# A change to a kernel

A Trainium2 kernel in raw Bass. Each change is traced through the code before it is run; then its result is given, and at the end why.

## The kernel

This version passes the check below. Parts that the changes do not touch are left out, as marked.

~~~python
from contextlib import ExitStack
import concourse.bass as bass
from concourse import mybir
F32 = mybir.dt.float32
F16 = mybir.dt.float16
BF16 = mybir.dt.bfloat16
U32 = mybir.dt.uint32
ACT = mybir.ActivationFunctionType
ALU = mybir.AluOpType
AX = mybir.AxisListType.X
P = 128
N = 64
T = 64
D = 256
KB = D // P
TOK = N * T
# ... lines 17 to 21 left out
CT = 4
CC = CT * N
NC = T // CT
HS = 64.0
WS = 256.0
NH = 16
CAP = N // NH
DH = 64
NT = TOK // P
INNER = 1024
# ... lines 32 to 37 left out
NVEC = 50
NCON = 220
def build(nc, a, out):
    with ExitStack() as ctx:
# ... lines 42 to 45 left out
        res = sb("res", [P, KB, TOK])
        h1 = sb("h1", [P, KB, T + 1, N])
        h2 = sb("h2", [P, KB, T, N])
        area_w = sb("area_w", [P, 3 * KB * G4])
        area_h = sb("area_h", [P, 4 * KB * G4], F16)
        area_x = sb("area_x", [P, 4 * CT * G4 * N // P])
        area_s = sb("area_s", [P, 7 * KB * D + 3584])
        def view(area, at, *shape):
            n = 1
            for x in shape:
                n *= x
            v = area[:, at:at + n]
            if len(shape) == 1:
                return v
            names = "abcde"[:len(shape)]
            return v.rearrange(f"p ({' '.join(names)}) -> p {' '.join(names)}",
                               **{m: x for m, x in zip(names[:-1], shape)})
# ... lines 63 to 100 left out
        vec = sb("vec", [P, NVEC])
# ... lines 102 to 106 left out
        cmask, inhalf, offhalf = con[:, 200:204], con[:, 204:206], con[:, 206:208]
        pmagic, nmagic = con[:, 208:209], con[:, 209:210]
        pround, nround = con[:, 210:211], con[:, 211:212]
        own_time = con[:, 212:220]
# ... lines 111 to 136 left out
        bank = [ctx.enter_context(nc.psum_tensor(f"bank{j}", [P, 512], F32)) for j in range(8)]
        ld = {k: sem(f"loaded_{k}") for k in ("small", "wd", "w0", "w1", "wx0", "wx1", "wh0", "wh1")}
        ldg = [sem(f"loaded_group{g}") for g in range(NG)]
        S = {}
        def sg(name):
            if name not in S:
                S[name] = sem(name)
            return S[name]
# ... lines 145 to 151 left out
        BO, LNG, LNB, B3, ALPHA, BQ, BK = 24, 26, 28, 30, 32, 34, 42
# ... lines 153 to 219 left out
        def l0_dve(dve):
# ... lines 221 to 238 left out
            def add_row(g):
                for j in range(KB):
# ... lines 241 to 243 left out
                    dve.tensor_tensor(ypre[:, j, :].rearrange("p (t n) -> p t n", n=GN),
                                      bank[3 + 3 * j][:].rearrange("p (t n) -> p t n", n=GN),
                                      cb[:, j, g * GN:(g + 1) * GN].unsqueeze(1).to_broadcast([P, T, GN]),
                                      ALU.add).then_inc(sg("y_added"), 1)
# ... lines 248 to 290 left out
        def l0_act(act):
            act.preload_act_table(ACT.Gelu)
            sums = [2]
            def junk_free():
                act.wait_ge(sg("abs"), sums[0])
# ... lines 296 to 310 left out
            def beside(g):
                if g == 0:
                    act.wait_ge(sg("init"), 7)
                    act.activation(muabs[:, 0:4], vec[:, MUR:MUR + 4], ACT.Abs).then_inc(sg("abs"), 1)
# ... lines 315 to 358 left out
        def mix_bound(dve):
            dve.wait_ge(sg("abs"), 2)
            dve.tensor_tensor(bcol, muabs[:, 0:4], muabs[:, 4:8], ALU.add).then_inc(sg("bound"), 1)
            dve.wait_ge(sg("bound"), 1)
            dve.tensor_reduce(one(bd, MU), bcol, AX, ALU.max).then_inc(sg("bound"), 1)
        def key_bound(dve):
# ... lines 365 to 367 left out
            dve.tensor_reduce(one(bd, KQ), kbound, AX, ALU.max).then_inc(sg("bound"), 1)
            dve.tensor_tensor(kbsq, kbound, kbound, ALU.mult).then_inc(sg("bound"), 1)
        def sum_bounds(dve):
            dve.wait_ge(sg("bound_ps"), 2)
            dve.tensor_reduce(one(bd, VB), bank[7][:, 2:4], AX, ALU.max).then_inc(sg("bound"), 1)
            dve.wait_ge(sg("abs"), ABS_ALL)
            dve.tensor_reduce(one(bd, X1), xsum, AX, ALU.add).then_inc(sg("bound"), 1)
            dve.wait_ge(sg("bound"), 7)
            dve.tensor_scalar(one(bd, X1), one(bd, X1), 1.0, None, ALU.add).then_inc(sg("bound"), 1)
# ... lines 377 to 424 left out
        def split_high(act, name, p):
# ... lines 426 to 428 left out
            act.activation(hi, raw_, ACT.Identity, scale=s).then_inc(sg("split_hi"), 1)
        def split_low(dve, name, p):
            dve.wait_ge(sg("split_hi"), split_at(name, p))
            raw_, hi, lo, s = piece(name, p)
            dve.scalar_tensor_tensor(lo, raw_, s, hi, ALU.mult, ALU.subtract).then_inc(sg("split_lo"), 1)
        def f_high(act, j):
            act.activation(fwh[:, j], wsm[:, 4 + j], ACT.Identity, scale=s_fw[j]).then_inc(sg("split_hi"), 1)
# ... lines 436 to 439 left out
        def bias_tile(dve, l):
            for b0, b1, half in ((0, 2, 1), (2, 4, 0), (4, 8, 1)):
                dve.tensor_scalar(biasp[l][:, b0:b1, :], vec[:, GB[l] + b0:GB[l] + b1].unsqueeze(2)
                                  .to_broadcast([P, b1 - b0, N]), s_bias[half][l], None, ALU.mult)\
                   .then_inc(sg("bias"), 1)
# ... lines 445 to 449 left out
        def seed(act, l):
            def put(s):
                act.copy(gbank(l, s)[:], biasp[l].rearrange("p b n -> p (b n)")).then_inc(sg(f"seed{l}"), 1)
            return put
        def first_seeds(act, l):
            act.wait_ge(sg("bias"), 3 * l + 3)
# ... lines 456 to 458 left out
        def state_high(act):
            act.wait_ge(sg("bound"), SCALES)
            for l in range(2):
                act.activation(shi[l][:], cond[:], ACT.Identity, scale=s_cond).then_inc(sg("split_hi"), 1)
# ... lines 463 to 508 left out
        def wave_pe(pe):
# ... lines 510 to 516 left out
            def x_part(l, c, s):
                t = CT * c + s
                pe.wait_ge(sg(f"seed{l}"), t + 1)
                if s == 0:
                    pe.wait_ge(sg(("x1_split", "x2_split")[l]), c + 1)
# ... lines 522 to 578 left out
        def wave_act(act):
# ... lines 580 to 589 left out
            def tanh_cell(l, c, s):
                t = CT * c + s
                act.wait_ge(sg(f"cell{l}"), t + 1)
                act.activation(tc[l][:], cel[l][:], ACT.Tanh, scale=0.5).then_inc(sg(f"tanhC{l}"), 1)
# ... lines 594 to 605 left out
            def key_square(c):
# ... lines 607 to 609 left out
                act.copy(flat3(ksh[:, 0]), flat3(ksq)).then_inc(sg("f_high"), 1)
            def inner(q, s, l):
                st = stages(q)
                f = st["F"]
                if f is not None:
                    if (s, l) == (0, 0):
                        mix_high("k", f)
                    if (s, l) == (1, 0):
                        act.wait_ge(sg("f_done"), 3 * f + F_AT["k"])
                        act.activation(flat3(kact), bank[1][:], ACT.Relu, scale=s_relu).then_inc(sg("k_relu"), 1)
# ... lines 620 to 622 left out
                    if (s, l) == (2, 0):
                        act.wait_ge(sg("f_done"), 3 * f + F_AT["r"])
                        act.activation(flat3(rg), bank[0][:], ACT.Tanh, scale=s_rt).then_inc(sg("r_tanh"), 1)
# ... lines 626 to 655 left out
        def wave_dve(dve):
            def x_low(l, c):
                high, split = (("x1_high", "x1_split"), ("x2_high", "x2_split"))[l]
                dve.wait_ge(sg(high), c + 1)
                dve.scalar_tensor_tensor(buf((xs, x2s)[l], c, 1), tokens(c), s_x[l], buf((xs, x2s)[l], c, 0),
                                         ALU.mult, ALU.subtract).then_inc(sg(split), 1)
            def cell(l, c, s):
# ... lines 663 to 665 left out
                dve.scalar_tensor_tensor(mi[l], g[:, 0:2, :], 1.0, g[:, 2:4, :], ALU.add, ALU.mult)\
                   .then_inc(sg(f"own{l}"), 1)
                dve.wait_ge(sg(f"tanhB{l}"), t + 1)
                dve.scalar_tensor_tensor(mf[l], g[:, 4:6, :], 1.0, cel[l][:], ALU.add, ALU.mult)\
                   .then_inc(sg(f"own{l}"), 1)
                dve.wait_ge(sg(f"own{l}"), 2 * t + 2)
                dve.scalar_tensor_tensor(cel[l][:], mf[l], 0.5, mi[l], ALU.mult, ALU.add)\
                   .then_inc(sg(f"cell{l}"), 1)
            def state(l, c, s):
# ... lines 675 to 679 left out
                dve.scalar_tensor_tensor(ht, g[:, 6:8, :].rearrange("p k (a n) -> p k a n", a=1), 1.0, as4(tc[l]),
                                         ALU.add, ALU.mult).then_inc(sg(f"state{l}"), 1)
# ... lines 682 to 688 left out
            def difference(c):
                if not first(c):
                    dve.wait_ge(sg("state0"), CT * (c + 1))
                dve.tensor_tensor(dms.rearrange("p k (t n) -> p k t n", n=N), h1[:, :, bass.ds(CT * c + 1, CT), :],
                                  h1[:, :, bass.ds(CT * c, CT), :], ALU.subtract).then_inc(sg("diff"), 1)
            def mix(name, c, k):
# ... lines 695 to 697 left out
                dve.scalar_tensor_tensor(xmix[j][:, k, :], dms[:, k, :], vec[:, m + k:m + k + 1],
                                         step_tokens(k, CT * c), ALU.mult, ALU.add).then_inc(sg("mixed"), 1)
            def mix_low(name, c):
                j = "rk".index(name)
                dve.wait_ge(sg("f_high"), 3 * c + F_AT[name])
                dve.scalar_tensor_tensor(flat3(xmh[:, j, 1]), flat3(xmix[j]), s_mix, flat3(xmh[:, j, 0]),
                                         ALU.mult, ALU.subtract).then_inc(sg("f_low"), 1)
# ... lines 705 to 713 left out
            def residual(c):
                dve.wait_ge(sg("v_gated"), c + 1)
                dve.scalar_tensor_tensor(tokens(c), vg, s_v, tokens(c), ALU.mult, ALU.add).then_inc(sg("x2_done"), 1)
# ... lines 717 to 769 left out
        htok = h1[:].rearrange("p k t n -> p (k t n)")[:, 0:NT * D].rearrange("p (u d) -> p u d", d=D)
        wqkv = view(area_w, 0, NH, KB, 3 * DH)
        wo = area_h[:].bitcast(F32)[:, 0:NH // 2 * D].rearrange("p (m d) -> p m d", m=NH // 2)
        hgt = view(area_x, 0, KB, NT * P)
        aot = hgt
        gtb = view(area_s, 0, NT, 2, N)
        prep = view(area_s, 4096, NT, NH, CAP)
        bv = view(area_s, 4096, NH // 2, 2, DH)
        HG = NH // 4
# ... lines 779 to 787 stand in the diff
        area_q = h2[:].rearrange("p k t n -> p (k t n)")
        qk = view(area_q, 0, NH // 2, 2, NT * P // NH)
        vt = view(area_q, 4096, NH // 2, 2, 2, DH)
        gbt = [view(area_q, 6144 + 256 * j, 2, P) for j in range(4)]
        avt = view(area_q, 6144, NH // 2, NT * P // NH)
        aok = [view(area_q, 6144 + D * j, D) for j in range(4)]
# ... lines 794 to 817 left out
        def back(dve, g):
            dve.wait_ge(sg("yn_t"), g + 1)
            for k in range(KB):
                o = res[:, k, CC * g:CC * (g + 1)]
                dve.scalar_tensor_tensor(o, bank[TURN_BANK[g]][:, k * CC:(k + 1) * CC], vec[:, LNG + k:LNG + k + 1], o,
                                         ALU.mult, ALU.add).then_inc(sg("x3_done"), 1)
        def z_high(act, g):
            act.wait_ge(sg("x3_done"), KB * (g + 1))
            z = slice(CC * g, CC * (g + 1))
            act.activation(zsp[:, 0, :, z], res[:, :, z], ACT.Identity, scale=s_z).then_inc(sg("z_hi"), 1)
# ... lines 828 to 835 left out
        NP_ = NH // 2
        def l2_loads(sp):
            sp.wait_ge(sg("x_parts1"), NC)
            sp.dma_start(wqkv, a["wqkv"]).then_inc(sg("ld_wqkv"), 16)
            sp.wait_ge(sg("gates1"), T)
            sp.dma_start(wo, a["wo"]).then_inc(sg("ld_wo"), 16)
            sp.wait_ge(sg("pt_done"), NT // 2)
# ... lines 843 to 856 left out
        def chosen_turn(pe, d):
            if d < 2:
                pe.wait_ge(sg("tanhB0"), T)
            else:
                pe.wait_ge(sg("topk"), 1 + 25 * (d - 2) + 16)
            pe.wait_ge(sg("prep"), d + 1)
            for t in range(4):
                q = 4 * d + t
                pe.transpose(bank[4 + d % 2][:, t * P:(t + 1) * P], prep[:, 2 * q:2 * q + 2], ident)\
# ... lines 866 to 872 stand in the diff
            b4 = bank[3][:, 0:8 * NH].rearrange("p (i h) -> p i h", h=NH)
# ... lines 874 to 889 stand in the diff
            dve.memset(f8, -1000.0).then_inc(sg("topk"), 1)
        def vals(u):
# ... lines 892 to 915 stand in the diff
                   .then_inc(sg("dv"), 1)
# ... lines 917 to 932 stand in the diff
            else:
                pe.wait_ge(sg("k_relu"), NC)
                pe.wait_ge(sg("v_gated"), NC)
            if g + 1 > NC - 2:
# ... lines 937 to 943 left out
        def turn_copy(act, g):
            if g == 0:
                act.wait_ge(sg("mixed"), 2 * KB * NC)
            act.wait_ge(sg("htok_t"), g + 1)
            act.mul(htok[:, 2 * g:2 * g + 2, :].rearrange("p u d -> p (u d)"), bank[g % 3][:], 0.5)\
               .then_inc(sg("htok"), 1)
        def l2_pe(pe):
# ... lines 951 to 955 left out
            for g in range(NT // 2):
                if g == 0:
                    pe.wait_ge(sg("htok"), NT // 2)
# ... lines 959 to 965 left out
                mm.then_inc(sg("gb_turned"), 1)
                if g >= 1:
                    gather(pe, g - 1)
# ... lines 969 to 975 stand in the diff
            score_products(pe, 0)
# ... lines 977 to 999 stand in the diff
                        pe.wait_ge(sg("aok"), u - 3)
                    for k in range(KB):
                        mm = pe.transpose(bank[4 + u % 4][:, k * P:(k + 1) * P], aot[:, k, u * P:(u + 1) * P], ident)
# ... lines 1003 to 1007 left out
                        pe.wait_ge(sg("y"), v - 3)
                    pe.matmul(bank[v % 4][:, 0:D], gtb[:, v], aok[v % 4], start=True, stop=True)\
                      .then_inc(sg("y_ps"), 1)
# ... lines 1011 to 1017 stand in the diff
            for x in range(2):
                for j in range(2):
                    h = 2 * m + j
# ... lines 1021 to 1025 left out
            if m >= 4 and m % 2 == 0:
                pe.wait_ge(sg("vt"), m // 2 - 1)
            for hf in range(2):
                for j in range(2):
                    h = 2 * m + j
                    for s in range(2):
                        for k in range(KB):
                            mm = pe.matmul(bank[2 + m // 2 % 2][64 * s:64 * s + 64,
                                                               256 * (m % 2) + 128 * hf + 64 * j:][:, 0:DH],
                                           chosen_tokens(k, h, 128 * hf + 64 * s, 64), wqkv[:, h, k, 2 * DH:3 * DH],
                                           start=(k == 0), stop=(k == KB - 1))
# ... lines 1037 to 1043 stand in the diff
            if G:
                pe.wait_ge(sg("pblk"), 1)
            for hf in range(2):
                for m in range(HG):
                    for r in range(4):
                        for j in range(2):
                            e = slice(P * hf + 32 * r, P * hf + 32 * r + 32)
                            at = 32 * (HG * hf + m)
# ... lines 1052 to 1055 left out
        def scores_turned(pe, G):
            pe.wait_ge(sg("att"), 4 * G + 4)
            for hf in range(2):
                mm = pe.transpose(bank[0][0:32, P * hf:P * hf + P],
                                  att[G][:, 2 * HG * hf:2 * HG * (hf + 1)].rearrange("p a c -> p (a c)"), ident)
            mm.then_inc(sg("att_t"), 1)
        def weights_turned(pe, G):
            pe.wait_ge(sg("pt"), 5 * G + 5)
            for hf in range(2):
# ... lines 1065 to 1072 stand in the diff
                    for j in range(2):
                        for r in range(4):
                            e = slice(32 * r, 32 * r + 32)
                            at = 256 * G + 32 * (2 * m + hf)
                            mm = pe.matmul(bank[4 + r][64 * j:64 * j + 64, at:at + 32], vt[e, HG * G + m, hf, j, :],
                                           pblk[G][e, pair_block(G, hf, m, j)].rearrange("p t c -> p (t c)"),
                                           start=True, stop=True)
# ... lines 1080 to 1093 stand in the diff
                        mm = pe.matmul(out_bank(m, j)[64 * s:64 * s + 64, 256 * k:256 * k + 256],
                                       wo[64 * j:64 * j + 64, m, k * P + 64 * s:k * P + 64 * s + 64],
                                       avt[64 * j:64 * j + 64, m], start=True, stop=True)
            mm.then_inc(sg("ao_ps"), 1)
        def gather(pe, g):
            pe.wait_ge(sg("gb_copied"), g + 1)
            if g >= 2:
# ... lines 1101 to 1109 stand in the diff
                turn_copy(act, g)
            expo(act, 3)
            for g in range(EARLY_TURN + 4, NT // 2):
                turn_copy(act, g)
            for g in range(NT // 2):
# ... lines 1115 to 1141 stand in the diff
                    act.wait_ge(sg("y_ps"), u - 3)
                act.copy(aok[u % 4], bank[4 + u % 4][:, 0:D]).then_inc(sg("aok"), 1)
                if u in (1, 4, 7):
# ... lines 1145 to 1151 left out
            act.wait_ge(sg("moments"), 2 * NT + 3)
            for g in range(FIRST):
                normed(act, g)
# ... lines 1155 to 1160 stand in the diff
            act.activation(qk[:, m, 1], bank[4 + m % 4][:, 256:512], ACT.Identity, bias=vec[:, BK + m:BK + m + 1])\
               .then_inc(sg("qk_act"), 1)
        def projected_dve(dve, m):
            dve.wait_ge(sg("qk_ps"), m + 1)
            dve.tensor_scalar(qk[:, m, 0], bank[4 + m % 4][:, 0:256], vec[:, BQ + m:BQ + m + 1], None, ALU.add)
            dve.tensor_scalar(qk[:, m, 1], bank[4 + m % 4][:, 256:512], vec[:, BK + m:BK + m + 1], None, ALU.add)\
               .then_inc(sg("qk_dve"), 1)
        def values(dve, a_):
            if a_ == 0:
                dve.wait_ge(sg("ld_bv"), 16)
            dve.wait_ge(sg("v_ps"), a_ + 1)
            dve.tensor_tensor(vt[:, 2 * a_:2 * a_ + 2], bank[2 + a_ % 2][:].rearrange("p (m f j d) -> p m f j d", m=2, f=2, j=2),
                              bv[:, 2 * a_:2 * a_ + 2].unsqueeze(2).to_broadcast([P, 2, 2, 2, DH]), ALU.add)\
# ... lines 1174 to 1192 stand in the diff
            dve.tensor_reduce(amax[G], o.rearrange("p t c -> p c t"), AX, ALU.max).then_inc(sg("pt"), 1)
            dve.wait_ge(sg("pt"), 5 * G + 1)
            dve.tensor_tensor(pt[G][0:32].rearrange("p (t c) -> p t c", c=CAP), o,
                              amax[G].unsqueeze(1).to_broadcast([32, N, CAP]), ALU.subtract).then_inc(sg("pt"), 1)
        def expo_scores(act, G):
            act.wait_ge(sg("pt"), 5 * G + 2)
            act.activation(pt[G][0:32], pt[G][0:32], ACT.Exp, scale=DH ** -0.5).then_inc(sg("act_out"), 1)
        def weights(dve, G):
            dve.wait_ge(sg("act_out"), 5 + G)
            e = pt[G][0:32].rearrange("p (t c) -> p t c", c=CAP)
            dve.tensor_reduce(asum[G], e.rearrange("p t c -> p c t"), AX, ALU.add).then_inc(sg("pt"), 1)
            dve.wait_ge(sg("pt"), 5 * G + 3)
            dve.reciprocal(arec[G], asum[G]).then_inc(sg("pt"), 1)
            dve.wait_ge(sg("pt"), 5 * G + 4)
# ... lines 1207 to 1216 stand in the diff
        def weighted_copy(act, G, r):
            act.wait_ge(sg("av_ps"), G + 1)
            o, i = weighted_to(G, r)
            act.copy(o, i).then_inc(sg("avt_act"), 1)
        def weighted_copy_dve(dve, G, r):
# ... lines 1222 to 1239 stand in the diff
            largest_probs(dve, 2)
            soft(dve, 3)
            indices(dve, 2)
            chosen(dve, 2)
# ... lines 1244 to 1252 stand in the diff
            projected_dve(dve, 3)
# ... lines 1254 to 1278 stand in the diff
                if u == 11:
                    quant_weights(dve)
                if u in (16, 19, 22):
                    quant_clip(dve, (u - 16) // 3)
                dve.wait_ge(sg("y_ps"), u + 1)
                dve.tensor_tensor(htok[:, u], bank[u % 4][:, 0:D], htok[:, u], ALU.add).then_inc(sg("y"), 1)
                if u >= 1:
                    dve.wait_ge(sg("y"), u)
                    dve.bn_stats(stats[:, u - 1], htok[:, u - 1]).then_inc(sg("moments"), 1)
            dve.wait_ge(sg("y"), NT)
            dve.bn_stats(stats[:, NT - 1], htok[:, NT - 1]).then_inc(sg("moments"), 1)
# ... lines 1290 to 1293 left out
            dve.tensor_scalar(rstd, mv[:, :, 1], EPS_LN, None, ALU.add).then_inc(sg("moments"), 1)
# ... lines 1295 to 1298 left out
            dve.wait_ge(sg("res_b"), KB)
            for g in range(FIRST):
                back(dve, g)
# ... lines 1302 to 1311 stand in the diff
        tg3, gz, hl, pre4 = (view(area_x, 512 + 128 * j, KB, N) for j in range(4))
        def narrow(dt, area, at, words, *shape):
            return view(area, at, words).bitcast(dt).rearrange("p (a b) -> p a b", b=shape[-1])\
                if len(shape) == 2 else view(area, at, words).bitcast(dt)
        shi3, slo3 = narrow(F16, area_x, 1024, 64, KB, N), narrow(F16, area_x, 1088, 64, KB, N)
# ... lines 1317 to 1322 left out
        gsc, usc = view(area_x, 1856, 2), view(area_x, 1858, 2)
        sg_ = [view(area_x, 2048 + 512 * j, 512) for j in range(2)]
        u2 = [view(area_x, 3072 + 1024 * j, INNER) for j in range(2)]
        aq = [view(area_x, 5120 + 1024 * j, INNER) for j in range(2)]
        aqt = [narrow(BF16, area_s, 4608 + 512 * j, 512, IB, P) for j in range(2)]
# ... lines 1328 to 1336 stand in the diff
        wsum, winv, wscale = wst[:, 0:3], wst[:, 3:6], wst[:, 6:9]
        winvo, ceps, c127 = (wst[:, j:j + 1] for j in (9, 10, 11))
        ginv = wst[:, 12:13]
        bias3 = [narrow(F16, area_s, 4096 + 64 * j, 64, KB, N) for j in range(2)]
        wzhi, wzlo = (narrow(F16, area_s, 5632 + 256 * j, 256, KB, D) for j in range(2))
        zsp = half_words(area_q, 0, 2 * KB * TOK // 2, 2, KB, TOK)
# ... lines 1343 to 1345 left out
        leakt = cond2
        bankh = [bank[j][:].bitcast(F16) for j in range(8)]
        def l3_loads(sp):
# ... lines 1349 to 1355 stand in the diff
            with sp.Fori(0, NT // 2) as c:
                sp.wait_ge(sg("x4"), 2 * c + 2)
                sp.dma_start(out[:, :, bass.ds(c * 2 * P, 2 * P)], res[:, :, bass.ds(c * 2 * P, 2 * P)])\
                  .then_inc(sg("stored"), 16)
            sp.wait_ge(sg("stored"), 16 * (NT // 2))
        def w3_prepare(dve):
            dve.wait_ge(sg("ld_w3"), 32)
            for j, v in enumerate((w3h.rearrange("p k m -> p (k m)"), w3z.rearrange("p k m -> p (k m)"),
                                   vec[:, B3:B3 + KB])):
                dve.tensor_reduce(mx[:, j:j + 1], v, AX, ALU.max, apply_absolute_value=True).then_inc(sg("wpmax"), 1)
        def w3_split(dve):
# ... lines 1367 to 1395 left out
            dve.tensor_scalar(leak[:], vec[:, ALPHA:ALPHA + KB], -1.0, 1.0, ALU.mult, ALU.add).then_inc(sg("w3_own"), 1)
# ... lines 1397 to 1400 left out
        def quant_sum(act, j):
# ... lines 1402 to 1404 left out
            act.activation(wjunk, raw[j], ACT.Abs, accum_out=wsum[:, j:j + 1]).then_inc(sg("wsum"), 1)
        def quant_weights(dve):
            dve.wait_ge(sg("wsum_all"), 1)
            dve.tensor_scalar(winv, wsum, 1.0 / (D * INNER), EPS_Q, ALU.mult, ALU.max).then_inc(sg("wst"), 1)
# ... lines 1409 to 1422 left out
        def quant_store(act, j):
            act.wait_ge(sg("ao_ps"), NP_)
            act.wait_ge(sg("wq_clip"), j + 1)
            act.activation(wq_[j], raw[j], ACT.Identity, bias=nmagic).then_inc(sg("wq"), 1)
# ... lines 1427 to 1441 left out
        def l3_pe(pe):
            sums = lambda b, s: bank[s][:, b * N:(b + 1) * N]
# ... lines 1444 to 1552 left out
        def l3_act(act):
# ... lines 1554 to 1588 left out
            def slot(i, par=None):
# ... lines 1590 to 1600 left out
                if c is not None:
                    act.wait_ge(sg("f2_t"), c + 1)
                    act.activation(xqt.rearrange("p k m -> p (k m)"), bankh[0][:, 2 * P:4 * P], ACT.Identity,
                                   bias=nround).then_inc(sg("xqt"), 1)
# ... lines 1605 to 1634 left out
        def l3_dve(dve):
# ... lines 1636 to 1641 left out
            def mix_leak(t):
                dve.wait_ge(sg("pre4"), 2 * t + 1)
                dve.wait_ge(sg("hl"), t + 1)
                dve.scalar_tensor_tensor(pre4, gz, 0.5, hl, ALU.mult, ALU.add).then_inc(sg("pre4"), 1)
# ... lines 1646 to 1654 left out
            def largest(u, par):
                dve.wait_ge(sg("u2"), 2 * u + 2)
                dve.tensor_reduce(qmax, u2[par], AX, ALU.max, apply_absolute_value=True).then_inc(sg("q_own"), 1)
# ... lines 1658 to 1663 left out
            def slot(i, par=None):
# ... lines 1665 to 1703 left out
                if f is not None:
                    dve.wait_ge(sg("f1_own"), 3 * f + 3)
                    dve.tensor_scalar(xq[1 - par], bank[2][:, 0:D], kr, ROUND, ALU.mult, ALU.add).then_inc(sg("xq"), 1)
# ... lines 1707 to 1726 left out
        def l3_pool(pool):
# ... lines 1728 to 1731 left out
            pool.partition_all_reduce(wsum, wsum, P, bass.bass_isa.ReduceOp.add).then_inc(sg("wsum_all"), 1)
# ... lines 1733 to 1746 left out
        def _(sp):
            for tile, name in ((vec, "vec"), (con, "con"), (cond, "cond"), (wg, "wg")):
                sp.dma_start(tile[:], a[name]).then_inc(ld["small"], 16)
            def group(g):
                sp.dma_start(xin[:, g], a["xt"][:, g]).then_inc(ldg[g], 16)
                sp.dma_start(area_x[:, 0:4096].rearrange("p (v y) -> p v y", v=2)[:, :, g * D:(g + 1) * D],
                             a["low"][:, g]).then_inc(ldg[g], 16)
            def raw_weight(name):
                sp.dma_start(rawv[name], a[name]).then_inc(ld[name], 16)
            group(0)
            sp.dma_start(wsm[:, 0:1], a["wsm"][:, 0:1]).then_inc(ld["wd"], 16)
            sp.dma_start(wsm[:, 1:4], a["wsm"][:, 1:4]).then_inc(ld["w0"], 16)
            group(1)
            group(2)
            sp.dma_start(wsm[:, 4:7], a["wsm"][:, 4:7]).then_inc(ld["w1"], 16)
# ... lines 1762 to 1799 left out
def blocks(np, w):
# ... lines 1801 to 1806 left out
        np.eye(P, dtype=np.float32),
# ... lines 1808 to 1856 left out
~~~

## The check

Each version is built for the chip and then run in the instruction-level simulator with its race detector on. The run must end, and the outputs must be finite and agree with the reference within bounds. A version can fail by a data race, a semaphore race, a deadlock, NaN or inf, wrong values, a read of memory that it has not written, or a refusal by the build. The simulator fills memory that was never written with NaN and refuses most reads of bytes that still belong to an earlier tile.

## Change 1, to the kernel above

~~~diff
--- before.py
+++ after.py
@@ -779,9 +779,9 @@
         pblk = [view(area_s, 5120 + 512 * j, 4 * HG, 8, CAP) for j in range(2)]
         pt = [view(area_s, 6144 + 256 * j, 256) for j in range(2)]
         att = [view(area_s, 6656 + 64 * j, 4 * HG, CAP) for j in range(2)]
-        lgs = view(area_x, 3072, NT, NH)
-        m8, i8 = view(area_x, 3584, NT, 8), view(area_x, 3840, NT, 8).bitcast(U32)
-        f8, s8 = view(area_x, 7168, NT, 8), view(area_x, 7424, NT, 8)
+        lgs = view(area_s, 6656, 8, NH)
+        m8, i8 = view(area_s, 6784, 8, 8), view(area_s, 6848, 8, 8).bitcast(U32)
+        f8, s8 = view(area_s, 6912, 8, 8), view(area_s, 6976, 8, 8)
         lmax, lsum, lrec, sel = (tiny[:, 32 * j:32 * j + 32] for j in range(4))
         sel2 = tiny[:, 176:192].rearrange("p (u j) -> p u j", j=2)
         amax, asum, arec = ([tiny[0:32, 192 + 12 * j + at:196 + 12 * j + at] for j in range(2)] for at in (0, 4, 8))
@@ -866,7 +866,7 @@
                   .then_inc(sg("pt_done"), 1)
         def expo(act, d):
             act.wait_ge(sg("lg_shift"), d + 1)
-            act.activation(lgs[:, 8 * d:8 * d + 8], lgs[:, 8 * d:8 * d + 8], ACT.Exp, scale=0.5)\
+            act.activation(lgs, lgs, ACT.Exp, scale=0.5)\
                .then_inc(sg("act_out"), 1)
         def shift(dve, d):
             e = slice(8 * d, 8 * d + 8)
@@ -874,16 +874,18 @@
             dve.wait_ge(sg("lg_ps"), d + 1)
             dve.tensor_reduce(lmax[:, e], b4, AX, ALU.max).then_inc(sg("lmax"), 1)
             dve.wait_ge(sg("lmax"), d + 1)
-            dve.tensor_tensor(lgs[:, e], b4, lmax[:, e].unsqueeze(2).to_broadcast([P, 8, NH]), ALU.subtract)\
+            if d:
+                dve.wait_ge(sg("prep"), d)
+            dve.tensor_tensor(lgs, b4, lmax[:, e].unsqueeze(2).to_broadcast([P, 8, NH]), ALU.subtract)\
                .then_inc(sg("lg_shift"), 1)
         def soft(dve, d):
             e = slice(8 * d, 8 * d + 8)
             dve.wait_ge(sg("act_out"), d + 1)
-            dve.tensor_reduce(lsum[:, e], lgs[:, e], AX, ALU.add).then_inc(sg("lsum"), 1)
+            dve.tensor_reduce(lsum[:, e], lgs, AX, ALU.add).then_inc(sg("lsum"), 1)
             dve.wait_ge(sg("lsum"), 2 * d + 1)
             dve.reciprocal(lrec[:, e], lsum[:, e]).then_inc(sg("lsum"), 1)
             dve.wait_ge(sg("lsum"), 2 * d + 2)
-            dve.tensor_tensor(prep[:, e], lgs[:, e].unsqueeze(3).to_broadcast([P, 8, NH, CAP]),
+            dve.tensor_tensor(prep[:, e], lgs.unsqueeze(3).to_broadcast([P, 8, NH, CAP]),
                               lrec[:, e].unsqueeze(2).unsqueeze(3).to_broadcast([P, 8, NH, CAP]), ALU.mult)\
                .then_inc(sg("prep"), 1)
         def empty(dve, d):
@@ -892,24 +894,30 @@
             return bank[4 + u // 8 % 2][:, (u % 8) * N:(u % 8 + 1) * N]
         def largest_probs(dve, d):
             dve.wait_ge(sg("pt_done"), 4 * d + 4)
+            if d:
+                dve.wait_ge(sg("topk"), 1 + 25 * (d - 1) + 16)
             for u in range(8 * d, 8 * d + 8):
-                dve.max(m8[:, u, :], vals(u)).then_inc(sg("topk"), 1)
+                dve.max(m8[:, u % 8, :], vals(u)).then_inc(sg("topk"), 1)
         def indices(dve, d):
+            if d:
+                dve.wait_ge(sg("topk"), 1 + 25 * (d - 1) + 17)
             for u in range(8 * d, 8 * d + 8):
                 dve.wait_ge(sg("topk"), 1 + 25 * d + u % 8 + 1)
-                dve.max_index(i8[:, u, :], m8[:, u, :], vals(u)).then_inc(sg("topk"), 1)
+                dve.max_index(i8[:, u % 8, :], m8[:, u % 8, :], vals(u)).then_inc(sg("topk"), 1)
         def chosen(dve, d):
             e = slice(8 * d, 8 * d + 8)
             dve.wait_ge(sg("topk"), 1 + 25 * d + 16)
-            dve.tensor_scalar(f8[:, e, 0:CAP], i8[:, e, 0:CAP], -1.0, None, ALU.mult).then_inc(sg("topk"), 1)
+            if d:
+                dve.wait_ge(sg("dv"), 4 * (d - 1) + 2)
+            dve.tensor_scalar(f8[:, :, 0:CAP], i8[:, :, 0:CAP], -1.0, None, ALU.mult).then_inc(sg("topk"), 1)
             dve.wait_ge(sg("topk"), 1 + 25 * d + 17)
-            for u in range(8 * d, 8 * d + 8):
+            for u in range(8):
                 dve.max(s8[:, u, :], f8[:, u, :]).then_inc(sg("topk"), 1)
             dve.wait_ge(sg("topk"), 1 + 25 * d + 25)
-            dve.tensor_tensor(f8[:, e, 0:CAP], s8[:, e, 0:CAP], cmask.unsqueeze(1).to_broadcast([P, 8, CAP]),
+            dve.tensor_tensor(f8[:, :, 0:CAP], s8[:, :, 0:CAP], cmask.unsqueeze(1).to_broadcast([P, 8, CAP]),
                               ALU.mult).then_inc(sg("dv"), 1)
             dve.wait_ge(sg("dv"), 4 * d + 1)
-            dve.tensor_reduce(sel[:, e], f8[:, e, 0:CAP], AX, ALU.add).then_inc(sg("dv"), 1)
+            dve.tensor_reduce(sel[:, e], f8[:, :, 0:CAP], AX, ALU.add).then_inc(sg("dv"), 1)
             dve.wait_ge(sg("dv"), 4 * d + 2)
             for j in range(2):
                 dve.tensor_scalar(sel2[:, :, j], sel[:, e], inhalf[:, j:j + 1], offhalf[:, j:j + 1], ALU.mult, ALU.add)\
@@ -917,16 +925,22 @@
             dve.wait_ge(sg("dv"), 4 * d + 4)
             dve.tensor_tensor(gtb[:, e], negiota.unsqueeze(1).unsqueeze(2).to_broadcast([P, 8, 2, N]),
                               sel2.unsqueeze(3).to_broadcast([P, 8, 2, N]), ALU.is_equal).then_inc(sg("gt_built"), 1)
-        def on_act(g):
-            return g < 6 or g % 2 == 1
-        def gathered(eng, g):
+        def hg_bank(g, t):
+            return bank[(2, 6)[g % 2] + t]
+        def on_act(g, t):
+            return g < 6 or t == 0
+        def gathered(eng, g, t):
             eng.wait_ge(sg("hg_ps"), g + 1)
-            (eng.copy if on_act(g) else eng.tensor_copy)(
-                hgt[:, :, 2 * g * P:(2 * g + 2) * P], bank[2 + g % 2][:].rearrange("p (k x) -> p k x", k=KB))\
-                .then_inc(sg("hg_act" if on_act(g) else "hg_dve"), 1)
+            o = hgt.rearrange("p k (h t u c) -> p t k h u c", h=NH, t=2, c=CAP)[:, t, :, :, 2 * g:2 * g + 2, :]
+            o = o.rearrange("p k h u c -> p k h (u c)")
+            i = hg_bank(g, t)[:, 0:256].rearrange("p (k h x) -> p k h x", k=KB, h=NH)
+            (eng.copy if on_act(g, t) else eng.tensor_copy)(o, i)\
+                .then_inc(sg("hg_act" if on_act(g, t) else "hg_dve"), 1)
         def gathered_upto(pe, g):
-            n = len([x for x in range(g + 1) if on_act(x) == on_act(g)])
-            pe.wait_ge(sg("hg_act" if on_act(g) else "hg_dve"), n)
+            done = [on_act(x, t) for x in range(g + 1) for t in range(2)]
+            pe.wait_ge(sg("hg_act"), done.count(True))
+            if g >= 6:
+                pe.wait_ge(sg("hg_dve"), done.count(False))
         def turn(pe, g):
             if g >= 3:
                 pe.wait_ge(sg("htok"), g - 2)
@@ -969,7 +983,6 @@
             gather(pe, NT // 2 - 1)
             pe.wait_ge(sg("ld_wqkv"), 16)
             gathered_upto(pe, NT // 2 - 1)
-            gathered_upto(pe, NT // 2 - 2)
             pe.wait_ge(sg("gt_built"), 4)
             for m in range(4):
                 project(pe, m)
@@ -977,23 +990,23 @@
             project(pe, 4)
             scores_turned(pe, 0)
             project(pe, 5)
+            weights_turned(pe, 0)
             project(pe, 6)
-            weights_turned(pe, 0)
             project(pe, 7)
             score_products(pe, 1)
             pe.wait_ge(sg("ld_wo"), 16)
             weighted(pe, 0)
+            scores_turned(pe, 1)
             outputs(pe, 0)
-            scores_turned(pe, 1)
             outputs(pe, 1)
+            weights_turned(pe, 1)
             outputs(pe, 2)
-            weights_turned(pe, 1)
+            weighted(pe, 1)
             outputs(pe, 3)
-            weighted(pe, 1)
             for m in range(4, NP_):
                 outputs(pe, m)
-            pe.wait_ge(sg("ao_act"), NP_)
-            pe.wait_ge(sg("ao_dve"), NP_)
+            pe.wait_ge(sg("ao_act"), emptied(NP_ - 1, True))
+            pe.wait_ge(sg("ao_dve"), emptied(NP_ - 1, False))
             for u in range(NT + 2):
                 if u < NT:
                     if u >= 4:
@@ -1011,7 +1024,7 @@
             for g in range(FIRST):
                 turned(pe, g)
         def chosen_tokens(k, h, at, n):
-            return hgt[:, k, h + NH * at:h + NH * (at + n):NH] if at + n < NT * P // NH else hgt[:, k, h + NH * at::NH]
+            return hgt[:, k, 256 * h + at:256 * h + at + n]
         def project(pe, m):
             if m >= 4:
                 pe.wait_ge(sg("qk_dve" if m % 2 else "qk_act"), (m - 4) // 2 + 1)
@@ -1037,7 +1050,7 @@
             if m % 2:
                 mm.then_inc(sg("v_ps"), 1)
         def pair_block(G, hf, m, j):
-            return (2 * hf + j) * HG + m
+            return (2 * j + hf) * HG + m
         def score_products(pe, G):
             pe.wait_ge(sg("qk_act"), 2 * G + 2)
             pe.wait_ge(sg("qk_dve"), 2 * G + 2)
@@ -1065,8 +1078,7 @@
                 mm = pe.transpose(bank[1][:, 32 * hf:32 * hf + 32], pt[G][0:32, P * hf:P * hf + P], ident[0:32, 0:32])
             mm.then_inc(sg("pt_t"), 1)
         def weighted(pe, G):
-            if G == 0:
-                pe.wait_ge(sg("vt"), NP_ // 2)
+            pe.wait_ge(sg("vt"), NP_ // 4 * (G + 1))
             pe.wait_ge(sg("pblk"), G + 1)
             for hf in range(2):
                 for m in range(HG):
@@ -1080,14 +1092,21 @@
             mm.then_inc(sg("av_ps"), 1)
         def out_bank(m, j):
             return bank[(2 if m < HG or m % 2 else 0) + j]
+        def emptied(m, on_act):
+            return sum(1 for x in range(m + 1) for j in range(2) if (j == 0 or x < 2) == on_act)
         def outputs(pe, m):
-            if m % HG == 0:
-                pe.wait_ge(sg("avt_act"), 2 * (m // HG) + 2)
-                pe.wait_ge(sg("avt_dve"), 2 * (m // HG) + 2)
+            if m == 0:
+                pe.wait_ge(sg("vt"), NP_ // 2)
+                pe.wait_ge(sg("avt_act"), 4)
+            if m == HG:
+                pe.wait_ge(sg("avt_act"), 6)
+                pe.wait_ge(sg("avt_dve"), 2)
+                pe.wait_ge(sg("pblk"), 2)
             if m >= 1:
-                old = m - 1 if m <= HG else m - 2
-                pe.wait_ge(sg("ao_act"), old + 1)
-                pe.wait_ge(sg("ao_dve"), old + 1)
+                old = m - 1 if m < HG else m - 2
+                pe.wait_ge(sg("ao_act"), emptied(old, True))
+                if old >= 2:
+                    pe.wait_ge(sg("ao_dve"), emptied(old, False))
             for k in range(KB):
                 for s in range(2):
                     for j in range(2):
@@ -1101,9 +1120,13 @@
                 gathered_upto(pe, g - 2)
             for k in range(KB):
                 for s in range(2):
-                    mm = pe.matmul(bank[2 + g % 2][:, (2 * k + s) * P:(2 * k + s + 1) * P],
-                                   htok[:, 2 * g + s, k * P:(k + 1) * P], gbt[g % 4][:, s, :],
-                                   start=True, stop=True)
+                    for d in range(2):
+                        for t in range(2):
+                            e = slice(64 * t, 64 * t + 64)
+                            o = hg_bank(g, t)[64 * d:64 * d + 64, 0:256]
+                            mm = pe.matmul(o.rearrange("p (k h s c) -> p k s h c", k=KB, h=NH, s=2)[:, k, s],
+                                           htok[e, 2 * g + s, k * P + 64 * d:k * P + 64 * d + 64],
+                                           gbt[g % 4][e, s, e].rearrange("p (h c) -> p h c", h=NH), start=True, stop=True)
             mm.then_inc(sg("hg_ps"), 1)
         def l2_act(act):
             for g in range(EARLY_TURN, EARLY_TURN + 4):
@@ -1115,27 +1138,30 @@
                 act.wait_ge(sg("gb_turned"), g + 1)
                 if g >= 4:
                     act.wait_ge(sg("hg_ps"), g - 3)
-                act.copy(gbt[g % 4].rearrange("p s (t c h) -> p (s t) h c", t=2, h=NH),
-                         bank[g % 2][:, 0:2 * P].rearrange("p (t h c) -> p t h c", h=NH, c=CAP))\
+                act.copy(gbt[g % 4].rearrange("p s n -> p (s n)"), bank[g % 2][:, 0:2 * P])\
                    .then_inc(sg("gb_copied"), 1)
-                if g >= 1 and on_act(g - 1):
-                    gathered(act, g - 1)
-            gathered(act, NT // 2 - 1)
-            for m in (0, 2, 4):
-                projected(act, m)
+                for t in range(2):
+                    if g >= 1 and on_act(g - 1, t):
+                        gathered(act, g - 1, t)
+            gathered(act, NT // 2 - 1, 0)
+            projected(act, 0)
+            residual_bias(act, 0)
+            projected(act, 2)
+            projected(act, 4)
             expo_scores(act, 0)
             projected(act, 6)
-            for r in range(2):
+            residual_bias(act, 1)
+            for r in range(4):
                 weighted_copy(act, 0, r)
-            ao_out(act, 0)
-            ao_out(act, 1)
             expo_scores(act, 1)
-            ao_out(act, 2)
-            ao_out(act, 3)
+            for m in range(2):
+                for j in range(2):
+                    ao_out(act, m, j)
+            ao_out(act, 2, 0)
             for r in range(2):
                 weighted_copy(act, 1, r)
-            for m in range(HG, NP_):
-                ao_out(act, m)
+            for m in range(3, NP_):
+                ao_out(act, m, 0)
             for u in range(NT):
                 act.wait_ge(sg("ao_t"), u + 1)
                 if u >= 4:
@@ -1155,6 +1181,10 @@
             act.wait_ge(sg("w3_own"), W3_OWN)
             for g in range(2):
                 z_high(act, g)
+        def residual_bias(act, k):
+            if k == 0:
+                act.wait_ge(sg("x2_split"), NC)
+            act.activation(res[:, k, :], res[:, k, :], ACT.Identity, bias=vec[:, LNB + k:LNB + k + 1])               .then_inc(sg("res_b"), 1)
         def projected(act, m):
             act.wait_ge(sg("qk_ps"), m + 1)
             act.activation(qk[:, m, 0], bank[4 + m % 4][:, 0:256], ACT.Identity, bias=vec[:, BQ + m:BQ + m + 1])
@@ -1174,19 +1204,15 @@
                .then_inc(sg("vt"), 1)
         def own_scores(dve, G):
             dve.wait_ge(sg("score_ps"), G + 1)
-            blocks = [pblk[G].rearrange("p (f j m) t c -> p j f m t c", f=2, j=2)[:, j] for j in range(2)]
-            sums = [att[G].rearrange("p (f j m) c -> p j f m c", f=2, j=2)[:, j] for j in range(2)]
+            own = own_time.unsqueeze(1).unsqueeze(3).to_broadcast([P, 2 * HG, 8, CAP])
+            sums = att[G].rearrange("p (f j m) c -> p j f m c", f=2, j=2)
             for j in range(2):
-                for hf in range(2):
-                    i = dve.tensor_tensor(blocks[j][:, hf],
-                                          bank[j][:, P * hf:P * hf + P].rearrange("p (m t c) -> p m t c", t=8, c=CAP),
-                                          own_time.unsqueeze(1).unsqueeze(3).to_broadcast([P, HG, 8, CAP]), ALU.mult)
-                i.then_inc(sg("att"), 1)
+                dve.tensor_tensor(pblk[G][:, 2 * HG * j:2 * HG * (j + 1)],
+                                  bank[j][:, 0:256].rearrange("p (a t c) -> p a t c", t=8, c=CAP), own, ALU.mult)                   .then_inc(sg("att"), 1)
             for j in range(2):
                 dve.wait_ge(sg("att"), 4 * G + 1 + j)
-                for hf in range(2):
-                    i = dve.tensor_reduce(sums[j][:, hf], blocks[j][:, hf].rearrange("p m t c -> p m c t"), AX, ALU.add)
-                i.then_inc(sg("att"), 1)
+                dve.tensor_reduce(sums[:, j], pblk[G][:, 2 * HG * j:2 * HG * (j + 1)]
+                                  .rearrange("p (f m) t c -> p f m c t", f=2), AX, ALU.add).then_inc(sg("att"), 1)
         def shifted_scores(dve, G):
             dve.wait_ge(sg("att_t"), G + 1)
             o = bank[0][0:32, 0:256].rearrange("p (t c) -> p t c", c=CAP)
@@ -1207,10 +1233,14 @@
             dve.tensor_tensor(e, e, arec[G].unsqueeze(1).to_broadcast([32, N, CAP]), ALU.mult).then_inc(sg("pt"), 1)
         def blocks_of_weights(dve, G):
             dve.wait_ge(sg("pt_t"), G + 1)
-            dve.tensor_tensor(pblk[G], bank[1][:, 0:64].rearrange("p (a c) -> p a c", c=CAP).unsqueeze(2)
-                              .to_broadcast([P, 4 * HG, 8, CAP]),
-                              own_time.unsqueeze(1).unsqueeze(3).to_broadcast([P, 4 * HG, 8, CAP]), ALU.mult)\
-               .then_inc(sg("pblk"), 1)
+            own = own_time.unsqueeze(1).unsqueeze(3).to_broadcast([P, HG, 8, CAP])
+            u = bank[1][:, 0:64].rearrange("p (f j m c) -> p f j m c", f=2, j=2, c=CAP)
+            for j in range(2):
+                for hf in range(2):
+                    at = pair_block(G, hf, 0, j)
+                    i = dve.tensor_tensor(pblk[G][:, at:at + HG], u[:, hf, j].unsqueeze(2).to_broadcast([P, HG, 8, CAP]),
+                                          own, ALU.mult)
+            i.then_inc(sg("pblk"), 1)
         def weighted_to(G, r):
             return (avt[:, HG * G:HG * G + HG].rearrange("p m (f r x) -> p r m f x", f=2, r=4)[:, r],
                     bank[4 + r][:, 256 * G:256 * G + 256].rearrange("p (m f x) -> p m f x", m=HG, f=2))
@@ -1222,18 +1252,20 @@
             dve.wait_ge(sg("av_ps"), G + 1)
             o, i = weighted_to(G, r)
             dve.tensor_copy(o, i).then_inc(sg("avt_dve"), 1)
-        def ao_out(act, m):
+        def ao_out(act, m, j):
             act.wait_ge(sg("ao_ps"), m + 1)
             for k in range(KB):
-                i = act.activation(aot[:, k].rearrange("p (t m j c) -> p m j t c", m=NP_, j=2, c=CAP)[:, m, 0],
-                                   out_bank(m, 0)[:, 256 * k:256 * k + 256].rearrange("p (t c) -> p t c", c=CAP),
+                i = act.activation(aot[:, k].rearrange("p (u f m j c) -> p m j f u c", f=2, m=NP_, j=2, c=CAP)[:, m, j],
+                                   out_bank(m, j)[:, 256 * k:256 * k + 256].rearrange("p (f u c) -> p f u c", f=2, c=CAP),
                                    ACT.Identity, bias=vec[:, BO + k:BO + k + 1])
             i.then_inc(sg("ao_act"), 1)
         def ao_out_dve(dve, m):
             dve.wait_ge(sg("ao_ps"), m + 1)
-            dve.tensor_tensor(aot.rearrange("p k (t m j c) -> p m j k t c", m=NP_, j=2, c=CAP)[:, m, 1],
-                              out_bank(m, 1)[:].rearrange("p (k t c) -> p k t c", k=KB, c=CAP),
-                              vec[:, BO:BO + KB].unsqueeze(2).unsqueeze(3).to_broadcast([P, KB, N, CAP]), ALU.add)               .then_inc(sg("ao_dve"), 1)
+            for k in range(KB):
+                i = dve.tensor_scalar(aot[:, k].rearrange("p (u f m j c) -> p m j f u c", f=2, m=NP_, j=2, c=CAP)[:, m, 1],
+                                      out_bank(m, 1)[:, 256 * k:256 * k + 256].rearrange("p (f u c) -> p f u c", f=2, c=CAP),
+                                      vec[:, BO + k:BO + k + 1], None, ALU.add)
+            i.then_inc(sg("ao_dve"), 1)
         def l2_dve(dve):
             chosen(dve, 1)
             shift(dve, 3)
@@ -1244,9 +1276,8 @@
             largest_probs(dve, 3)
             indices(dve, 3)
             chosen(dve, 3)
-            for g in range(NT // 2):
-                if not on_act(g):
-                    gathered(dve, g)
+            for g in range(6, NT // 2):
+                gathered(dve, g, 1)
             w3_prepare(dve)
             projected_dve(dve, 1)
             values(dve, 0)
@@ -1254,25 +1285,20 @@
             own_scores(dve, 0)
             values(dve, 1)
             shifted_scores(dve, 0)
+            weights(dve, 0)
             projected_dve(dve, 5)
             values(dve, 2)
-            weights(dve, 0)
             blocks_of_weights(dve, 0)
             projected_dve(dve, 7)
             values(dve, 3)
             own_scores(dve, 1)
-            for r in range(2, 4):
-                weighted_copy_dve(dve, 0, r)
             shifted_scores(dve, 1)
-            ao_out_dve(dve, 0)
             weights(dve, 1)
-            ao_out_dve(dve, 1)
             blocks_of_weights(dve, 1)
             ao_out_dve(dve, 2)
-            ao_out_dve(dve, 3)
             for r in range(2, 4):
                 weighted_copy_dve(dve, 1, r)
-            for m in range(HG, NP_):
+            for m in range(3, NP_):
                 ao_out_dve(dve, m)
             w3_split(dve)
             for u in range(NT):
@@ -1302,10 +1328,7 @@
                 if g in (3, 4):
                     z_low(dve, g - 3)
         def l2_pool(pool):
-            pool.wait_ge(sg("x2_split"), NC)
-            for k in range(KB):
-                pool.tensor_scalar(res[:, k, :], res[:, k, :], vec[:, LNB + k:LNB + k + 1], None, ALU.add)\
-                    .then_inc(sg("res_b"), 1)
+            return
         LAG = dict(F1=1, F2=2, U=3, Q=4, A=5, F3=6, X4=7)
         DEEP = max(LAG.values()) + max(LAG.values()) % 2
         h3 = [view(area_x, 256 * j, KB, 2, N) for j in range(2)]
@@ -1328,9 +1351,9 @@
         ot = [view(area_s, 6144 + 256 * j, D) for j in range(2)]
         w3h, w3z = (g0[j][:].rearrange("p b n -> p (b n)").rearrange("p (k m) -> p k m", k=KB) for j in range(2))
         w3hi, w3lo = (narrow(F16, area_s, 6656 + 256 * j, 256, KB, D) for j in range(2))
-        raw = [view(area_q, KB * INNER * j, KB * INNER) for j in range(3)]
-        wjunk = area_h[:].bitcast(F32)[:, 0:KB * INNER]
-        wq_ = [view(area_w, 1024 * j, 1024).bitcast(BF16) for j in range(3)]
+        raw = [view(area_w, KB * INNER * j, KB * INNER) for j in range(3)]
+        wjunk = area_h[:].bitcast(F32)[:, KB * INNER:2 * KB * INNER]
+        wq_ = [area_h[:, 2048 * (j + 1):2048 * (j + 2)].bitcast(BF16) for j in range(3)]
         wgq, wuq = (wq_[j].rearrange("p (k m) -> p k m", k=KB) for j in range(2))
         wdq = wq_[2].rearrange("p (b m) -> p b m", b=IB)
         wst = sb("wst", [P, 15])
@@ -1349,7 +1372,7 @@
             for j in range(2):
                 sp.dma_start((w3h, w3z)[j], a["w3"][:, j]).then_inc(sg("ld_w3"), 16)
         def l3_raw_loads(sp):
-            sp.wait_ge(sg("av_ps"), 2)
+            sp.wait_ge(sg("v_ps"), NP_ // 2)
             for j, n in enumerate(("wgate", "wup", "wdown")):
                 sp.dma_start(raw[j].rearrange("p (k m) -> p k m", m=a[n].shape[2]), a[n]).then_inc(sg("ld_raw"), 16)
         def l3_store(sp):
~~~

### Trace

1. Hunks in order.
 - lgs, m8, i8, f8, s8 move from area_x to area_s 6656..7040 and shrink to one group of 8.
 - expo, shift, soft, largest_probs, indices and chosen index them without d; five waits are added on prep, topk and dv.
 - on_act, gathered and gathered_upto become per (g, t); hg_bank uses banks 2, 3, 6, 7; hgt is laid out (h t u c).
 - l2_pe is reordered, with new final waits on ao_act and ao_dve.
 - chosen_tokens is contiguous; pair_block becomes (j f m).
 - weighted waits vt per G; outputs gets new waits through emptied.
 - gather uses 64x64 tiles.
 - l2_act and l2_dve are reordered; residual_bias moves from pool to ACT.
 - own_scores and blocks_of_weights are regrouped; ao_out and ao_out_dve are split by j and reordered.
 - raw moves to area_w; wjunk and wq_ move to area_h; the raw loads wait on v_ps.

2. Space in area_s: it holds 7*512+3584 = 7168 words. lgs 6656..6784, m8 to 6848, i8 to 6912, f8 to 6976, s8 to 7040, so all fit. prep ends at 6144 and pt at 6656. The only printed overlaps are att (6656..6784) and w3hi/w3lo (6656..7168). att is written by own_scores(0), after soft(3) and chosen(3) in the DVE stream. ACT's last access to lgs, expo(3), precedes soft(3)'s `act_out` wait of 4. w3_split comes still later. Whether the wave uses 6656..7040 when empty, shift(0) or largest_probs(0) run stands in lines left out.

3. Does single buffering break the router? `shift(d)` waits prep >= d, so soft(d-1) has read lgs. shift(3) needs soft(2) ahead of it: l2_dve runs chosen(1), shift(3), largest_probs(2), soft(3), and no soft(2) appears there, so soft(2) belongs to the earlier wave. topk per d is 8+8+1+8 = 25. largest_probs(2) waits 1+25+16 = 42, which indices(1) meets; indices(2) waits 43, met by the tensor_scalar in chosen(1). chosen(2) waits dv >= 6, the reduce of d = 1, before f8 is rewritten. s8 is protected by the same wait. Columns CAP..7 of f8 are never rewritten, so one memset of -1000 still serves. Order among the early groups in the wave is not printed, but the existing topk constants already number chosen(d-1) before largest_probs(d).

4. Why the move is needed: gathered(0) now writes scattered columns over all of area_x while chosen(2) and chosen(3) may still run. With the router buffers in area_s nothing printed remains there.

5. The gather's arithmetic. The turned gtb has rows (j n) and columns (t h c), non-zero only for j = t, because sel2 uses inhalf/offhalf. gbt is now a plain copy, so `gbt[g % 4][e, s, e]` is that diagonal block. lhsT is htok on the same 64 rows, 64 features; the output has 64 partitions at 64d, shape [64,16,4], equal to the rhs. Columns (k h s c) = 2*16*2*4 = 256. gathered reads (k h x), x = (s c) = 8, into hgt u = 2g..2g+1. Each word is written once and shapes agree.

6. Could two row tiles hit one PSUM bank? The Trainium skill's PSUM page says different row tiles must not write one bank at once. The row tile is 64t and the bank is 2+t or 6+t, so each row tile has its own bank; d differs only by column tile. Every matmul is start and stop, so cleared has_written bits harm no open group.

7. Bank reuse. Bank 3 was the logits bank: gather(0) waits gb_copied 1, issued by ACT after expo(3), which waits lg_shift 4, and shift(3) has then read bank 3. Bank 2 was a turn bank, drained by htok >= 16. Banks 6 and 7 belong to earlier phases; the last turn needs the finished wave and chosen_turn uses 4 and 5. The wave lines are left out, but no later printed reader of 6 or 7 exists before project.

8. Counts for gathered_upto. hg_act: g = 0..5 give 12, g = 6..15 give 10, so 22; ACT issues 21 in its loop plus gathered(15, 0). hg_dve: 10, from range(6, 16). gather(8) waits gathered_upto(6): act 13, dve 1, both of which are issued without needing gather(8). The pair of one g sits in two banks, so ACT and DVE do not collide.

9. Position order. hgt is (h t u c), so a head's 256 columns are contiguous and position is (t u c). The softmax reductions run over all time positions, so permuting them is harmless. ao_out maps (f u c) back to aot (u f m j c), which is the (t h c) row order that gtb expects in the y matmul.

10. Attention blocks. Scores lie at 32*(HG*hf+m) in bank j, so bank columns are (f m t c), matching pblk[8j:8j+8]. att stays (f j m), so scores_turned is unaffected. bank[1] columns are (f j m c); u[:, hf, j] goes to pair_block(G, hf, 0, j). att counts are still four per G. Is the reduce legal? Its input has free dims f, m, c, t, four at most with f and m contiguous, within the ISA's four-dim layout on the SBUF page.

11. Deadlock walk. PE: project 0..3, score 0, project 4, turn 0, project 5, weights_turned(0) wanting pt 5. DVE gives it by weights(0) before projected_dve(5); that needs expo_scores(0), after projected(4) on ACT. No cycle. project(6) wants vt 2, given by values(1). score_products(1) wants pblk 1, qk_act 4, qk_dve 4, all issued.
 weighted(0), then scores_turned(1) wants att 8. outputs(0) wants vt 4, avt_act 4. ACT copies four r, then expo_scores(1) wants pt 7, from shifted_scores(1). outputs(1) wants ao_act 2; outputs(2) wants 4. weights_turned(1) and weighted(1) follow weights(1) and blocks_of_weights(1), which DVE issues before ao_out_dve(2). outputs(3) wants ao_act 5, ao_dve 1: ACT's ao_out(2, 0) precedes the G = 1 copies. outputs(4) wants avt_act 6, avt_dve 2. End: ao_act 4+6 = 10, ao_dve 6, matching the loops.

12. Output banks. m = 3 reuses 2/3 after m = 2; m = 4 takes 0/1 with pblk 2 awaited; m = 5 waits old = 3, m = 6 old = 4, m = 7 old = 5: right occupants. outputs(0) overwrites the value banks only after vt 4. weighted(1) writes banks 4..7 after avt_act 4, so G = 0 reads are over. aot overlays hgt, but every project precedes outputs(0) on PE, whose matmuls complete in order.

13. Quantization buffers. raw 3*2048 = 6144 words fills area_w, where wqkv was; v_ps 4 follows the last v product, the final read of wqkv. wjunk is words 2048..4096 of area_h, beyond wo (0..2048). wq_[0] covers words 1024..2048, in wo, and quant_store waits ao_ps NP_. wq_[1] and wq_[2] cover wjunk, written earlier by ACT; quant_store waits wq_clip, which DVE gives only after its wait on wsum_all. Another l3 view in area_w or area_h could stand in left-out lines; nothing printed does.

14. residual_bias on ACT waits x2_split NC and increments res_b twice; DVE waits KB = 2 before back. In-place Identity with a pointer bias is legal on ACT. The pool has nothing left to order.

15. No printed fault remains. The riskiest new access is the early router write into area_s 6656..7040 during the wave, whose users are left out; next is raw over wqkv, closed by `sp.wait_ge(sg("v_ps"), NP_ // 2)`. Were there a failure, a race on area_s would be the likeliest. The forecast is a pass.

Verdict before the run: it passes the check (chance of passing: 75 in 100).

### Result

The version passed the check. It also gave the right result on a Trainium2 chip.

## Why change 1 passed

A near version failed with a data race:

~~~text
RaceCondition: Single-core race (core 0)
WRITE(area_x) without proper synchronization with prior op READ(area_x) which is DVE instruction #1160, but this WRITE is only synchronized with DVE instructions through #1159.
Prior Instruction I-10189 : DVE MaxIndex wait:S[topk]>=52 out=[dt.uint32@area_x_set+3968:[[8192, 128], [1, 8]]] in=[dt.float32@area_x_set+3712:[[8192, 128], [1, 8]], dt.float32@bank4_set:[[512, 128], [1, 64]]]  update:S[topk]++1
Current Instruction I-8283 : ACT TensorCopy wait:S[hg_ps]>=1 out=[dt.float32@area_x_set+128:[[8192, 128], [256, 32], [1, 8]]] in=[dt.float32@bank3_set:[[512, 128], [1, 256]]]  update:S[hg_act]++1
~~~

From that version to this one (the hunks that bear on the fault; one other is left out):

~~~diff
--- before.py
+++ after.py
@@ -780,7 +780,7 @@
         pt = [view(area_s, 6144 + 256 * j, 256) for j in range(2)]
         att = [view(area_s, 6656 + 64 * j, 4 * HG, CAP) for j in range(2)]
-        lgs = view(area_x, 3072, NT, NH)
-        m8, i8 = view(area_x, 3584, NT, 8), view(area_x, 3840, NT, 8).bitcast(U32)
-        f8, s8 = view(area_x, 7168, NT, 8), view(area_x, 7424, NT, 8)
+        lgs = view(area_s, 6656, 8, NH)
+        m8, i8 = view(area_s, 6784, 8, 8), view(area_s, 6848, 8, 8).bitcast(U32)
+        f8, s8 = view(area_s, 6912, 8, 8), view(area_s, 6976, 8, 8)
         lmax, lsum, lrec, sel = (tiny[:, 32 * j:32 * j + 32] for j in range(4))
         sel2 = tiny[:, 176:192].rearrange("p (u j) -> p u j", j=2)
@@ -875,14 +875,16 @@
             dve.tensor_reduce(lmax[:, e], b4, AX, ALU.max).then_inc(sg("lmax"), 1)
             dve.wait_ge(sg("lmax"), d + 1)
-            dve.tensor_tensor(lgs[:, e], b4, lmax[:, e].unsqueeze(2).to_broadcast([P, 8, NH]), ALU.subtract)\
+            if d:
+                dve.wait_ge(sg("prep"), d)
+            dve.tensor_tensor(lgs, b4, lmax[:, e].unsqueeze(2).to_broadcast([P, 8, NH]), ALU.subtract)\
                .then_inc(sg("lg_shift"), 1)
         def soft(dve, d):
             e = slice(8 * d, 8 * d + 8)
             dve.wait_ge(sg("act_out"), d + 1)
-            dve.tensor_reduce(lsum[:, e], lgs[:, e], AX, ALU.add).then_inc(sg("lsum"), 1)
+            dve.tensor_reduce(lsum[:, e], lgs, AX, ALU.add).then_inc(sg("lsum"), 1)
             dve.wait_ge(sg("lsum"), 2 * d + 1)
             dve.reciprocal(lrec[:, e], lsum[:, e]).then_inc(sg("lsum"), 1)
             dve.wait_ge(sg("lsum"), 2 * d + 2)
-            dve.tensor_tensor(prep[:, e], lgs[:, e].unsqueeze(3).to_broadcast([P, 8, NH, CAP]),
+            dve.tensor_tensor(prep[:, e], lgs.unsqueeze(3).to_broadcast([P, 8, NH, CAP]),
                               lrec[:, e].unsqueeze(2).unsqueeze(3).to_broadcast([P, 8, NH, CAP]), ALU.mult)\
                .then_inc(sg("prep"), 1)
@@ -893,22 +895,28 @@
         def largest_probs(dve, d):
             dve.wait_ge(sg("pt_done"), 4 * d + 4)
+            if d:
+                dve.wait_ge(sg("topk"), 1 + 25 * (d - 1) + 16)
             for u in range(8 * d, 8 * d + 8):
-                dve.max(m8[:, u, :], vals(u)).then_inc(sg("topk"), 1)
+                dve.max(m8[:, u % 8, :], vals(u)).then_inc(sg("topk"), 1)
         def indices(dve, d):
+            if d:
+                dve.wait_ge(sg("topk"), 1 + 25 * (d - 1) + 17)
             for u in range(8 * d, 8 * d + 8):
                 dve.wait_ge(sg("topk"), 1 + 25 * d + u % 8 + 1)
-                dve.max_index(i8[:, u, :], m8[:, u, :], vals(u)).then_inc(sg("topk"), 1)
+                dve.max_index(i8[:, u % 8, :], m8[:, u % 8, :], vals(u)).then_inc(sg("topk"), 1)
         def chosen(dve, d):
             e = slice(8 * d, 8 * d + 8)
             dve.wait_ge(sg("topk"), 1 + 25 * d + 16)
-            dve.tensor_scalar(f8[:, e, 0:CAP], i8[:, e, 0:CAP], -1.0, None, ALU.mult).then_inc(sg("topk"), 1)
+            if d:
+                dve.wait_ge(sg("dv"), 4 * (d - 1) + 2)
+            dve.tensor_scalar(f8[:, :, 0:CAP], i8[:, :, 0:CAP], -1.0, None, ALU.mult).then_inc(sg("topk"), 1)
             dve.wait_ge(sg("topk"), 1 + 25 * d + 17)
-            for u in range(8 * d, 8 * d + 8):
+            for u in range(8):
                 dve.max(s8[:, u, :], f8[:, u, :]).then_inc(sg("topk"), 1)
             dve.wait_ge(sg("topk"), 1 + 25 * d + 25)
-            dve.tensor_tensor(f8[:, e, 0:CAP], s8[:, e, 0:CAP], cmask.unsqueeze(1).to_broadcast([P, 8, CAP]),
+            dve.tensor_tensor(f8[:, :, 0:CAP], s8[:, :, 0:CAP], cmask.unsqueeze(1).to_broadcast([P, 8, CAP]),
                               ALU.mult).then_inc(sg("dv"), 1)
             dve.wait_ge(sg("dv"), 4 * d + 1)
-            dve.tensor_reduce(sel[:, e], f8[:, e, 0:CAP], AX, ALU.add).then_inc(sg("dv"), 1)
+            dve.tensor_reduce(sel[:, e], f8[:, :, 0:CAP], AX, ALU.add).then_inc(sg("dv"), 1)
             dve.wait_ge(sg("dv"), 4 * d + 2)
             for j in range(2):
~~~

The rule is in the message: a write must be ordered after a prior read of the same words.

The new `gathered` scatters each group over `hgt`, which is `area_x`. The near version's ACT write for g = 0, t = 1 starts at 128 and takes 32 runs of 8 words, 256 apart. Run 14 is 3712..3720 and run 15 is 3968..3976. With m8 at 3584 and i8 at 3840, those are `m8[:, 16]` and `i8[:, 16]`, the operands of `indices(dve, 2)` at u = 16 (`wait:S[topk]>=52`). ACT waited only for `hg_ps` 1, which orders it through DVE #1159, not the MaxIndex #1160.

The passing kernel before the change kept the buffers in area_x, but there `gathered` for g = 0 wrote only words 0..256 and 4096..4352; 3072 is reached at g = 12.

This version closes the overlap with `lgs = view(area_s, 6656, 8, NH)` and the four views after it, ending at 7040. Sharing one group of 8 then needs the previous group's last read ordered before the next group's write, and the change adds waits that state this: `prep` >= d in `shift`, `topk` in `largest_probs` and `indices`, and `dv` >= 4(d - 1) + 2 in `chosen`. Each follows the previous group's last read. No run shows these waits removed (not run).

The trace in hindsight. The forecast was right. Step 4 decided it: the scattered gather no longer meets router buffers, and the near version's message confirms that danger. Step 3 correctly closes the single-group reuse.

Step 1 is false in "five waits are added on prep, topk and dv": one on prep, two on topk and one on dv make four. Its "wjunk and wq_ move to area_h" is false for `wjunk`, which was already in area_h and only moves from words 0..2048 to 2048..4096. Its "split by j" holds for `ao_out` alone: `ao_out_dve` still handles only j = 1 and is split by k.

Step 2 left earlier wave users of area_s 6656..7040 open, and step 13 left other views of area_w and area_h open; step 13's "fills area_w" also needs G4, whose value the code printed does not give; the message's row of 8192 words for area_x, which is 8 * G4, makes it 1024, so the step holds. Step 3 inferred where soft(2) stands from left-out lines. The passing run met no race in any of these. Step 15's guess that a race on area_s was likeliest is unsupported; the near failure was on area_x.

To carry over. When a copy's destination goes from a contiguous block to strided columns, list the words its first trip writes and check every live buffer in that area; when buffers shrink to one group, check a wait on the previous group's last read.
